# The per-row quantisation factors of the feed-forward input on VectorE, rewritten from two-column to one-column instructions, with the fq_v counts renumbered

A Trainium2 kernel in raw Bass, reviewed for correctness before it was run.

## The reference

~~~python
import numpy as np
import jax
import jax.numpy as jnp
def _softmax(x, axis=-1):
    return jax.nn.softmax(x, axis=axis)
def _gelu(x):
    return jax.nn.gelu(x, approximate=True)
def _silu(x):
    return jax.nn.silu(x)
def _sigmoid(x):
    return jax.nn.sigmoid(x)
def _layernorm(x, axis=-1, eps=1e-05):
    m = jnp.mean(x, axis=axis, keepdims=True)
    v = jnp.var(x, axis=axis, keepdims=True)
    return (x - m) / jnp.sqrt(v + eps)
def _scatter_add(tgt, idx, src, axis=0):
    return tgt.at[idx].add(src)
def _segment_sum(src, seg, n):
    return jax.ops.segment_sum(src, seg, n)
kernel_name = 'mk_decoder_postln_d1_seqx_r4_1c386c'
def setup_inputs(seed: int=0):
    np.random.seed(seed)
    _w = jnp.asarray
    def _rec_inputs():
        import jax
        import jax.numpy as jnp
        _rk = jax.random.key(seed)
        x = -0.0002928 + 1 * jax.random.normal(jax.random.fold_in(_rk, 1), (16, 256, 256), jnp.float32)
        _lenS = 256 - jax.random.randint(jax.random.fold_in(_rk, 7), (16,), 0, max(1, 256 // 4) + 1, jnp.int32)
        _lenS2 = 256 - jax.random.randint(jax.random.fold_in(_rk, 8), (16,), 0, max(1, 256 // 4) + 1, jnp.int32)
        _ctx_1024P = jax.random.normal(jax.random.fold_in(_rk, 11), (16, 16, 256), jnp.float32)
        _ctx_1024c = jax.random.dirichlet(jax.random.fold_in(_rk, 511), 0.3 * jnp.ones((16,), jnp.float32), (16, 256))
        _ctx_1024t = jnp.einsum('bsk,bkd->bsd', _ctx_1024c, _ctx_1024P)
        _ctx_1024t = _ctx_1024t * jax.lax.rsqrt(jnp.mean(jnp.square(_ctx_1024t)) + 1e-12) * 0.953939
        ctx_1024 = -1.39393e-06 + 0.999914 * (_ctx_1024t + 0.3 * jax.random.normal(jax.random.fold_in(_rk, 611), (16, 256, 256), jnp.float32))
        return (x, ctx_1024)
    x, ctx_1024 = _rec_inputs()
    def _L0_attn_setup():
        import jax, jax.numpy as jnp
        import numpy as np
        D_MODEL = 256
        NHEAD = 16
        MAX_LEN = 512
        B, L = (2, 512)
        key = jax.random.key(seed)
        ks = jax.random.split(key, 6)
        s = 0.02
        inp = {'queries': jax.random.normal(ks[0], (B, L, D_MODEL), dtype=jnp.float32), 'Wq': jax.random.normal(ks[1], (D_MODEL, D_MODEL), dtype=jnp.float32) * s, 'bq': jnp.zeros((D_MODEL,), dtype=jnp.float32), 'Wk': jax.random.normal(ks[2], (D_MODEL, D_MODEL), dtype=jnp.float32) * s, 'bk': jnp.zeros((D_MODEL,), dtype=jnp.float32), 'Wv': jax.random.normal(ks[3], (D_MODEL, D_MODEL), dtype=jnp.float32) * s, 'bv': jnp.zeros((D_MODEL,), dtype=jnp.float32), 'Wo': jax.random.normal(ks[4], (D_MODEL, D_MODEL), dtype=jnp.float32) * s, 'bo': jnp.zeros((D_MODEL,), dtype=jnp.float32)}
        m = jnp.arange(2 * MAX_LEN - 1, dtype=jnp.float32)
        pb_row = -jnp.abs(MAX_LEN - 1 - m) / MAX_LEN
        inp['pos_bias'] = jnp.tile(pb_row[None, :], (NHEAD, 1))
        return inp
    _L0_attn_all = _L0_attn_setup()
    _L0_attn_in = {k: v for k, v in _L0_attn_all.items() if k in ('Wq', 'bq', 'Wk', 'bk', 'Wv', 'bv', 'Wo', 'bo', 'pos_bias')}
    del _L0_attn_all
    def _L0_xattn_setup():
        import jax, jax.numpy as jnp
        import numpy as np
        B, S, H, NH = (2, 512, 256, 4)
        DH = H // NH
        EPS = 1e-06
        def _parallel_stabilized(qh, kh, vh, ig, fg):
            log_fg = jax.nn.log_sigmoid(fg)
            cs = jnp.cumsum(log_fg, axis=2)
            ltr = jnp.tril(jnp.ones((qh.shape[2], qh.shape[2]), dtype=bool))
            log_fg_mat = jnp.where(ltr, cs - jnp.swapaxes(cs, 2, 3), -jnp.inf)
            log_D = log_fg_mat + jnp.swapaxes(ig, 2, 3)
            max_log_D = jnp.max(log_D, axis=-1, keepdims=True)
            D = jnp.exp(log_D - max_log_D)
            qk = jnp.einsum('bhsd,bhtd->bhst', qh, kh) / jnp.sqrt(jnp.float32(DH))
            C = qk * D
            normalizer = jnp.maximum(jnp.abs(jnp.sum(C, axis=-1, keepdims=True)), jnp.exp(-max_log_D))
            return jnp.einsum('bhst,bhtd->bhsd', C / (normalizer + EPS), vh)
        key = jax.random.key(seed)
        ks = jax.random.split(key, 6)
        q = jax.random.normal(ks[0], (B, S, H), dtype=jnp.float32)
        k = jax.random.normal(ks[1], (B, S, H), dtype=jnp.float32)
        v = jax.random.normal(ks[2], (B, S, H), dtype=jnp.float32)
        igate_kernel = jax.random.normal(ks[3], (3 * H, NH), dtype=jnp.float32) * 0.02
        fgate_kernel = jax.random.normal(ks[4], (3 * H, NH), dtype=jnp.float32) * 0.02
        igate_bias = jax.random.normal(ks[5], (NH,), dtype=jnp.float32) * 0.1
        fgate_bias = jnp.linspace(3.0, 6.0, NH, dtype=jnp.float32)
        outnorm_scale = jnp.ones((H,), dtype=jnp.float32)
        return {'q': q, 'k': k, 'v': v, 'igate_kernel': igate_kernel, 'igate_bias': igate_bias, 'fgate_kernel': fgate_kernel, 'fgate_bias': fgate_bias, 'outnorm_scale': outnorm_scale}
    _L0_xattn_all = _L0_xattn_setup()
    _L0_xattn_in = {k: v for k, v in _L0_xattn_all.items() if k in ('igate_kernel', 'igate_bias', 'fgate_kernel', 'fgate_bias', 'outnorm_scale')}
    del _L0_xattn_all
    def _L0_ffn_setup():
        import jax, jax.numpy as jnp
        import numpy as np
        HIDDEN = 256
        INNER = 1024
        def _weight_quant(w):
            scale = 1.0 / jnp.clip(jnp.mean(jnp.abs(w)), 1e-05)
            wq = jnp.clip(jnp.round(w * scale), -1.0, 1.0) / scale
            return w + jax.lax.stop_gradient(wq - w)
        def _act_quant(x):
            scale = 127.0 / jnp.clip(jnp.max(jnp.abs(x), axis=-1, keepdims=True), 1e-05)
            xq = jnp.clip(jnp.round(x * scale), -128.0, 127.0) / scale
            return x + jax.lax.stop_gradient(xq - x)
        def _bitlinear(x, w):
            return jnp.einsum('bsi,oi->bso', _act_quant(x), _weight_quant(w))
        key = jax.random.key(seed)
        k0, k1, k2, k3 = jax.random.split(key, 4)
        x = jax.random.normal(k0, (4, 512, HIDDEN), dtype=jnp.float32)
        w_gate = jax.random.normal(k1, (INNER, HIDDEN), dtype=jnp.float32) / np.sqrt(HIDDEN)
        w_up = jax.random.normal(k2, (INNER, HIDDEN), dtype=jnp.float32) / np.sqrt(HIDDEN)
        w_down = jax.random.normal(k3, (HIDDEN, INNER), dtype=jnp.float32) / np.sqrt(INNER)
        return {'x': x, 'w_gate': w_gate, 'w_up': w_up, 'w_down': w_down}
    _L0_ffn_all = _L0_ffn_setup()
    _L0_ffn_in = {k: v for k, v in _L0_ffn_all.items() if k in ('w_gate', 'w_up', 'w_down')}
    del _L0_ffn_all
    return {'x': x, 'ctx_1024': ctx_1024, 'L0_attn_Wq': _L0_attn_in['Wq'], 'L0_attn_bq': _L0_attn_in['bq'], 'L0_attn_Wk': _L0_attn_in['Wk'], 'L0_attn_bk': _L0_attn_in['bk'], 'L0_attn_Wv': _L0_attn_in['Wv'], 'L0_attn_bv': _L0_attn_in['bv'], 'L0_attn_Wo': _L0_attn_in['Wo'], 'L0_attn_bo': _L0_attn_in['bo'], 'L0_attn_pos_bias': _L0_attn_in['pos_bias'], 'L0_xattn_igate_kernel': _L0_xattn_in['igate_kernel'], 'L0_xattn_igate_bias': _L0_xattn_in['igate_bias'], 'L0_xattn_fgate_kernel': _L0_xattn_in['fgate_kernel'], 'L0_xattn_fgate_bias': _L0_xattn_in['fgate_bias'], 'L0_xattn_outnorm_scale': _L0_xattn_in['outnorm_scale'], 'L0_ffn_w_gate': _L0_ffn_in['w_gate'], 'L0_ffn_w_up': _L0_ffn_in['w_up'], 'L0_ffn_w_down': _L0_ffn_in['w_down']}
def reference(x, ctx_1024, L0_attn_Wq, L0_attn_bq, L0_attn_Wk, L0_attn_bk, L0_attn_Wv, L0_attn_bv, L0_attn_Wo, L0_attn_bo, L0_attn_pos_bias, L0_xattn_igate_kernel, L0_xattn_igate_bias, L0_xattn_fgate_kernel, L0_xattn_fgate_bias, L0_xattn_outnorm_scale, L0_ffn_w_gate, L0_ffn_w_up, L0_ffn_w_down):
    import jax
    import jax.numpy as jnp
    def _L0_attn_ref(queries, Wq, bq, Wk, bk, Wv, bv, Wo, bo, pos_bias):
        import jax, jax.numpy as jnp
        import numpy as np
        D_MODEL = 256
        NHEAD = 16
        MAX_LEN = 512
        B, L = (2, 512)
        Bq, L1, D = queries.shape
        L2 = L1
        H = NHEAD
        Dh = D // H
        q = queries @ Wq.T + bq
        k = queries @ Wk.T + bk
        v = queries @ Wv.T + bv
        q = q.reshape(Bq, L1, H, Dh).transpose(0, 2, 1, 3)
        k = k.reshape(Bq, L2, H, Dh).transpose(0, 2, 1, 3)
        v = v.reshape(Bq, L2, H, Dh).transpose(0, 2, 1, 3)
        idx = jnp.arange(L1)[:, None] - jnp.arange(L2)[None, :] + (L2 - 1)
        attn_mask = pos_bias[:, idx]
        scale = 1.0 / jnp.sqrt(jnp.asarray(Dh, dtype=q.dtype))
        scores = jnp.einsum('bhqd,bhkd->bhqk', q, k) * scale + attn_mask[None]
        attn = jax.nn.softmax(scores, axis=-1)
        heads = jnp.einsum('bhqk,bhkd->bhqd', attn, v)
        out = heads.transpose(0, 2, 1, 3).reshape(Bq, L1, D)
        return out @ Wo.T + bo
    def _L0_xattn_ref(q, k, v, igate_kernel, igate_bias, fgate_kernel, fgate_bias, outnorm_scale):
        import jax, jax.numpy as jnp
        import numpy as np
        B, S, H, NH = (2, 512, 256, 4)
        DH = H // NH
        EPS = 1e-06
        def _parallel_stabilized(qh, kh, vh, ig, fg):
            log_fg = jax.nn.log_sigmoid(fg)
            cs = jnp.cumsum(log_fg, axis=2)
            ltr = jnp.tril(jnp.ones((qh.shape[2], qh.shape[2]), dtype=bool))
            log_fg_mat = jnp.where(ltr, cs - jnp.swapaxes(cs, 2, 3), -jnp.inf)
            log_D = log_fg_mat + jnp.swapaxes(ig, 2, 3)
            max_log_D = jnp.max(log_D, axis=-1, keepdims=True)
            D = jnp.exp(log_D - max_log_D)
            qk = jnp.einsum('bhsd,bhtd->bhst', qh, kh) / jnp.sqrt(jnp.float32(DH))
            C = qk * D
            normalizer = jnp.maximum(jnp.abs(jnp.sum(C, axis=-1, keepdims=True)), jnp.exp(-max_log_D))
            return jnp.einsum('bhst,bhtd->bhsd', C / (normalizer + EPS), vh)
        Bq, Sq, Hq = q.shape
        x = jnp.concatenate([q, k, v], axis=-1)
        ig = x @ igate_kernel + igate_bias
        fg = x @ fgate_kernel + fgate_bias
        ig = jnp.transpose(ig, (0, 2, 1))[..., None]
        fg = jnp.transpose(fg, (0, 2, 1))[..., None]
        qh = jnp.transpose(q.reshape(Bq, Sq, NH, DH), (0, 2, 1, 3))
        kh = jnp.transpose(k.reshape(Bq, Sq, NH, DH), (0, 2, 1, 3))
        vh = jnp.transpose(v.reshape(Bq, Sq, NH, DH), (0, 2, 1, 3))
        h = _parallel_stabilized(qh, kh, vh, ig, fg)
        mean = jnp.mean(h, axis=-1, keepdims=True)
        var = jnp.mean((h - mean) ** 2, axis=-1, keepdims=True)
        h_norm = (h - mean) * jax.lax.rsqrt(var + 1e-05)
        h_norm = h_norm * outnorm_scale.reshape(1, NH, 1, DH)
        out = jnp.transpose(h_norm, (0, 2, 1, 3)).reshape(Bq, Sq, Hq)
        return out
    def _L0_ffn_ref(x, w_gate, w_up, w_down):
        import jax, jax.numpy as jnp
        import numpy as np
        HIDDEN = 256
        INNER = 1024
        def _weight_quant(w):
            scale = 1.0 / jnp.clip(jnp.mean(jnp.abs(w)), 1e-05)
            wq = jnp.clip(jnp.round(w * scale), -1.0, 1.0) / scale
            return w + jax.lax.stop_gradient(wq - w)
        def _act_quant(x):
            scale = 127.0 / jnp.clip(jnp.max(jnp.abs(x), axis=-1, keepdims=True), 1e-05)
            xq = jnp.clip(jnp.round(x * scale), -128.0, 127.0) / scale
            return x + jax.lax.stop_gradient(xq - x)
        def _bitlinear(x, w):
            return jnp.einsum('bsi,oi->bso', _act_quant(x), _weight_quant(w))
        gate = jax.nn.silu(_bitlinear(x, w_gate))
        up = _bitlinear(x, w_up)
        return _bitlinear(gate * up, w_down)
    x = _layernorm(x + _L0_attn_ref(x, L0_attn_Wq, L0_attn_bq, L0_attn_Wk, L0_attn_bk, L0_attn_Wv, L0_attn_bv, L0_attn_Wo, L0_attn_bo, L0_attn_pos_bias), axis=-1)
    x = _layernorm(x + _L0_xattn_ref(x, ctx_1024, ctx_1024, L0_xattn_igate_kernel, L0_xattn_igate_bias, L0_xattn_fgate_kernel, L0_xattn_fgate_bias, L0_xattn_outnorm_scale), axis=-1)
    x = _layernorm(x + _L0_ffn_ref(x, L0_ffn_w_gate, L0_ffn_w_up, L0_ffn_w_down), axis=-1)
    return x
_drawn_inputs = setup_inputs
def setup_inputs(seed=0):
    import zlib
    import numpy as np
    out = dict(_drawn_inputs(seed))
    spreads = {'L0_attn_bq': (0.0, 0.8),
     'L0_attn_bk': (0.0, 0.8),
     'L0_attn_bv': (0.0, 0.1),
     'L0_attn_bo': (0.0, 0.1),
     'L0_xattn_outnorm_scale': (1.0, 0.2)}
    factors = {'L0_attn_Wq': 8.0,
     'L0_attn_Wk': 8.0,
     'L0_attn_Wv': 7.395,
     'L0_attn_pos_bias': 8.0,
     'L0_xattn_igate_bias': 8.0}
    for name, (base, spread) in spreads.items():
        noise = np.random.default_rng([zlib.crc32(name.encode()), seed]).standard_normal(out[name].shape)
        drawn = base * np.exp(spread * noise) if base else spread * noise
        out[name] = jnp.asarray(drawn.astype(out[name].dtype))
    for name, factor in factors.items():
        out[name] = (out[name] * factor).astype(out[name].dtype)
    return out
~~~

## The kernel before

This version passed the check below.

Parts that the change does not touch are left out, as marked.

~~~python
import concourse.bass as bass
import concourse.mybir as mybir
from contextlib import ExitStack
F32 = mybir.dt.float32
BF16 = mybir.dt.bfloat16
ALU = mybir.AluOpType
ACT = mybir.ActivationFunctionType
AX = mybir.AxisListType
B, S, D = 16, 256, 256
NH, DH = 16, 16
XH, XD = 4, 64
FI = 1024
P = 128
TT = S // P
KT = D // P
FT = FI // P
NG, GH = 4, 4
LEAD = 4
NEG_LEAD = 2
POOL_HEADS = (2, 5, 7, 10, 12)
RING = 8
MAGIC = 12582912.0
LOW = -3.0e38
Q_PARTS = (0, 1, 0, 1, 2, 0)
K_PARTS = (0, 0, 1, 1, 0, 2)
KS_ROWS = DH * len(Q_PARTS)
# ... lines 27 to 36 left out
def build(nc, x, ctx, Wq, bq, Wk, bk, Wv, bv, Wo, bo, pos_bias, ig_w, ig_b, fg_w, fg_b, norm_w,
          w_gate, w_up, w_down, out):
    es = ExitStack()
    with es:
        def sb(name, shape, dt=F32):
            return es.enter_context(nc.sbuf_tensor(name, shape, dt))
        def sig(name, per_batch=1):
            return Signal(es.enter_context(nc.semaphore(name)), per_batch)
        ident = sb("ident", [P, P])
        ident_b = sb("ident_b", [P, P], BF16)
        magic = sb("magic", [P, 1])
        minus_half = sb("minus_half", [P, 8])
        bias = sb("bias", [P, NH, S + P])
        wqT, wkT, wvT, woT = (sb(n, [P, KT, D]) for n in ("wqT", "wkT", "wvT", "woT"))
# ... lines 51 to 60 left out
        w_inv = sb("w_inv", [P, 4])
        w_gu = sb("w_gu", [P, 4])
        xin = sb("xin", [P, 2, TT, D])
        xT = sb("xT", [P, KT, S])
# ... lines 65 to 100 left out
        x2 = sb("x2", [P, TT, D])
        fs = sb("fs", [P, 8, TT])
        xr = att
        xq = sb("xq", [P, TT, D], BF16)
# ... lines 105 to 115 left out
        tern = [hq[:, :, :].rearrange("p t i -> p (t i)"), th[:, :, :].rearrange("p a c -> p (a c)").bitcast(BF16),
                hq[:, :, :].rearrange("p t i -> p (t i)")]
        ones = cx[:, 0, D:D + XD]
        pb = [es.enter_context(nc.psum_tensor(n, [P, 512], F32))
              for n in ("pS0", "pS1", "pT0", "pT1", "pO", "pA", "pB", "pC")]
        pS, pT, pO, shared = pb[0:2], pb[2:4], pb[4], pb[5:8]
        g_set = sig("g_set")
        d_w = [sig(f"d_w{i}") for i in range(4)]
        d_bias = [sig(f"d_bias{i}") for i in range(4)]
        d_qk, d_gates, gb_neg = sig("d_qk"), sig("d_gates"), sig("gb_neg")
        d_rows = [sig(f"d_rows{i}") for i in range(3)]
        d_wf, d_wt = sig("d_wf"), [sig(f"d_wt{i}") for i in range(3)]
        ws_v, wm_ps, wi_v, wr_a, wt_v, w_set = (sig("ws_v"), sig("wm_ps"), sig("wi_v", 2), sig("wr_a"), sig("wt_v"),
                                                sig("w_set"))
        gw_set = sig("gw_set")
        v_set = sig("v_set")
        p_set = sig("p_set")
        x_in = sig("x_in", 16)
        pj_xT = sig("pj_xT")
        mm_out = sig("mm_out", 16)
        xT_sb = sig("xT_sb")
        pj_q, pj_k, pj_v = sig("pj_q"), sig("pj_k"), sig("pj_v")
        q_f, k_f = sig("q_f"), sig("k_f")
        v_sb = sig("v_sb")
        split, k_first = sig("split", 8), sig("k_first")
        stack = sig("stack", 16 * 12)
        s_ps = sig("s_ps", NH)
        s_mx = sig("s_mx", NH * TT)
        neg_a, neg_g = sig("neg_a", NH - len(POOL_HEADS)), sig("neg_g", NH)
        t_ps, p_sb = sig("t_ps", NH), sig("p_sb", NH)
        o_ps, o_sb = sig("o_ps", NG), sig("o_sb", NG)
        ott, att_v, attT_ps, attT_sb = sig("ott", 2), sig("att_v", 4), sig("attT_ps"), sig("attT_sb")
        xb_in, xb_g = sig("xb_in", 16), sig("xb_g")
        wo_ps, ln1, x1_a = sig("wo_ps"), sig("ln1", 5), sig("x1_a", TT)
        rs_e = [sig(f"rs_e{i}", TT) for i in range(3)]
        rs_g = [sig(f"rs_g{i}") for i in range(3)]
        rs_s = [sig(f"rs_s{i}", TT) for i in range(3)]
        c_in = sig("c_in", 16 * TT)
        cxT_ps, cxT_sb, x1T_ps, x1T_sb = sig("cxT_ps"), sig("cxT_sb"), sig("x1T_ps"), sig("x1T_sb")
        gp_ps, gp_sb = sig("gp_ps"), sig("gp_sb")
        gt_ps, gt_a, mb_in = sig("gt_ps"), sig("gt_a", 5), sig("mb_in", 16)
        cs_v, am_g, mm_v, ar_v = sig("cs_v"), sig("am_g"), sig("mm_v"), sig("ar_v")
        am_ps, am_a = sig("am_ps"), sig("am_a", 2)
        d_sel, qk_ps, d_sb, c_sb, cv_ps, cv_sb = (sig("d_sel", XH), sig("qk_ps", XH), sig("d_sb", 2 * XH),
                                                 sig("c_sb", XH), sig("cv_ps", XH), sig("cv_sb", XH))
        gn_v, gn_g, ln2, x2_a = sig("gn_v", 16), sig("gn_g", 3), sig("ln2", 4), sig("x2_a", TT)
        nm_v, yc_v = sig("nm_v", 3), sig("yc_v")
        fq_v, xr_a, xq_g = sig("fq_v", 6), sig("xr_a", TT), sig("xq_g")
        xq_ps, xq_sb = sig("xq_ps"), sig("xq_sb")
        g_ps, u_ps, th_a, h_v = sig("g_ps", 4), sig("u_ps", 4), sig("th_a", 4), sig("h_v", 8)
        hs_v, hr_a, hq_g = sig("hs_v", 10), sig("hr_a", 2), sig("hq_g", 2)
        hq_in = [sig(f"hq_in{t}", 16) for t in range(TT)]
        y_ps, y_v, ln3, out_g = sig("y_ps", 2), sig("y_v", 2), sig("ln3", 4), sig("out_g")
        o_out = sig("o_out", 16)
        freed = {
            "xT": (xT_sb, 1), "q": (q_f, 1), "k": (k_f, 1), "v": (v_sb, 1), "ott0": (att_v, 3), "ott1": (att_v, 4),
            "attT": (attT_sb, 1), "wo": (ln1, 1), "cxT": (cxT_sb, 1), "x1T": (x1T_sb, 1), "gp": (gp_sb, 1),
            "gates": (gt_a, 3), "am": (am_a, 2), "qk0": (c_sb, 1), "qk1": (c_sb, 2), "qk2": (c_sb, 3), "qk3": (c_sb, 4),
            "cv0": (cv_sb, 1), "cv1": (cv_sb, 2), "cv2": (cv_sb, 3), "cv3": (cv_sb, 4), "xqT": (xq_sb, 1),
            "g0": (h_v, 1), "u0": (h_v, 2), "g1": (h_v, 3), "u1": (h_v, 4), "g2": (h_v, 5), "u2": (h_v, 6),
            "g3": (h_v, 7), "u3": (h_v, 8), "y0": (y_v, 1), "y1": (y_v, 2), "wm": (wi_v, 1),
        }
        leases, banks = [], {}
        def live(batch):
            return not isinstance(batch, int) or 0 <= batch < B
        def lease(eng, name, batch):
            if len(leases) >= len(shared):
                other, n = leases[-len(shared)]
                signal, k = freed[other]
                eng.wait_ge(signal.sem, signal.at(n, k))
            banks[name, batch] = shared[len(leases) % len(shared)]
            leases.append((name, batch))
            return banks[name, batch]
        def bank_of(name, batch):
            return banks[name, batch]
        block = es.enter_context(nc.Block())
        mrows = nc.dram_tensor("mrows", (XH, S), F32, kind="Internal").ap()
        def split_at(n, k):
            return split.at(n, k) - (4 if n > 0 else 0)
        G_ALL, G_IDENT, G_GATES = 13, 4, 6
        V_QK, V_BIAS, V_VO = 4, 5, 9
        @block.tensor
        def _(pe):
            def weight_turned(k):
                i, t = k // KT, k % KT
                if t == 0:
                    pe.wait_ge(d_w[i].sem, 16)
                if k >= 4:
                    pe.wait_ge(v_set.sem, k - 3)
                for o in range(KT):
                    ins = pe.transpose(pb[k % 4][:, o * P:o * P + P],
                                       wst[:, i * 512 + o * D + t * P:i * 512 + o * D + t * P + P], ident[:])
                ins.then_inc(p_set.sem, 1)
            def weight_mean(i):
                bank = lease(pe, "wm", i)
# ... lines 211 to 253 left out
            def values(b, g, par):
                if not live(b):
                    return
                G = b * NG + g
# ... lines 258 to 433 left out
            def rows_turned(f):
                if not live(f):
                    return
                bank = lease(pe, "xqT", f)[:, :].bitcast(BF16)
                pe.wait_ge(xq_g.sem, xq_g.at(f, 1))
                transposes(bank, xq[:, :, :], ident_b[:], xq_ps)
            def begin():
# ... lines 441 to 821 left out
        def _(pool):
# ... lines 823 to 832 left out
            step(pool.memset(fold[:], 0.0))
            step(pool.memset(minus_half[:], -0.5))
            step(pool.memset(magic[:], MAGIC))
            for i in range(2):
# ... lines 837 to 839 left out
            def rstd(batch, which):
# ... lines 841 to 843 left out
                if which < 2:
                    wait(pool, (x1_a, x2_a)[which], batch - 1, TT)
                pool.tensor_tensor(rs[:, which, :], ve[:, which, :], minus_half[:, 0:TT], ALU.pow)\
                    .then_inc(rs_g[which].sem, 1)
            def split_high(n, which):
# ... lines 849 to 875 left out
            def quantised_rows(f):
                if not live(f):
                    return
                pool.wait_ge(xr_a.sem, xr_a.at(f, TT))
                wait(pool, xq_ps, f - 1, 1)
                pool.tensor_scalar(xq[:], xr[:], 1.0, -MAGIC, ALU.mult, ALU.add).then_inc(xq_g.sem, 1)
            def inner_quantised(f, t):
                if not live(f):
# ... lines 884 to 902 left out
            def head_rstd(f):
# ... lines 904 to 906 left out
                pool.tensor_tensor(nrm[:, 7, :, :], nrm[:, 5, :, :],
                                   minus_half[:, 0:TT * XH].rearrange("p (t h) -> p t h", t=TT), ALU.pow)\
                    .then_inc(gn_g.sem, 1)
            r, z = slice(64, 64 + XH), slice(0, XH)
# ... lines 911 to 1088 left out
        def _(act):
# ... lines 1090 to 1098 left out
            def exponentials(b, s):
# ... lines 1100 to 1102 left out
                if s % GH == 0:
                    G = b * NG + s // GH - 1
# ... lines 1105 to 1143 left out
                wait(act, am_g, c - 1, 1)
                bank = bank_of("gates", c)
                act.activation(sp[r, :], bank[r, 0:S], ACT.Abs, bias=gate_b[r, :]).then_inc(gt_a.sem, 1)
                act.activation(gt[0:XH, :], bank[0:XH, 0:S], ACT.Identity, bias=gate_b[0:XH, :]).then_inc(gt_a.sem, 1)
                act.activation(gt[r, :], bank[r, 0:S], ACT.Relu, bias=gate_nb[r, :], scale=-1.0).then_inc(gt_a.sem, 1)
                act.wait_ge(gt_a.sem, gt_a.at(c, 1))
                act.activation(sp[r, :], sp[r, :], ACT.Exp, scale=-1.0).then_inc(gt_a.sem, 1)
            def gate_logs(c):
                if not live(c):
                    return
                act.wait_ge(gt_a.sem, gt_a.at(c, 4))
                act.activation(sp[r, :], sp[r, :], ACT.Ln, bias=1.0).then_inc(gt_a.sem, 1)
            def exponents(c, par):
                if not live(c):
                    return
                act.wait_ge(am_ps.sem, am_ps.at(c, 1))
                wait(act, d_sb, c - 1, 2 * XH)
                view = bank_of("am", c)[:, 0:2 * P].rearrange("p (t r) -> p t r", t=TT)
                act.activation(aT[:, :, :], view[:, :, 0:XH], ACT.Copy).then_inc(am_a.sem, 1)
                wait(act, nm_v, c - 2, 1)
                act.activation(emT[:, par, :, :], view[:, :, 64:64 + XH], ACT.Exp, scale=-1.0)\
                    .then_inc(am_a.sem, 1)
            def attention_copy(c):
                if not live(c):
                    return
                act.wait_ge(attT_ps.sem, attT_ps.at(c, 1))
                wait(act, qk_ps, c - 1, XH)
                act.activation(flat(attT[:, :, :]), bank_of("attT", c)[:, :], ACT.Copy).then_inc(attT_sb.sem, 1)
            def ctx_copy(c):
                if not live(c):
                    return
                act.wait_ge(cxT_ps.sem, cxT_ps.at(c, 1))
                wait(act, qk_ps, c - 1, XH)
                act.activation(flat(cxT[:, :, :]), bank_of("cxT", c)[:, :], ACT.Copy).then_inc(cxT_sb.sem, 1)
            def normed(batch, which, par):
                if not live(batch):
                    return
                o, y, signal = ((x1[:, par, :, :], y1, x1_a), (x2, y2, x2_a))[which]
                wait(act, rs_s[which], batch, TT)
                if which == 1:
                    wait(act, y_v, batch - 1, TT)
                for t in range(TT):
                    act.activation(o[:, t, :], y[:, t, :], ACT.Identity, bias=shift[:, which, t:t + 1],
                                   scale=rs[:, which, t:t + 1]).then_inc(signal.sem, 1)
            def quantised(f):
                if not live(f):
                    return
                act.wait_ge(fq_v.sem, fq_v.at(f, 4))
                if live(f + 1):
                    wait(act, attT_ps, f + 1, 1)
                for t in range(TT):
                    act.activation(xr[:, t, :], x2[:, t, :], ACT.Identity, bias=magic[:, :], scale=fs[:, 3, t:t + 1])\
                        .then_inc(xr_a.sem, 1)
            def x1_copy(c):
                if not live(c):
                    return
                act.wait_ge(x1T_ps.sem, x1T_ps.at(c, 1))
                act.wait_ge(wo_ps.sem, wo_ps.at(c, 1))
                act.activation(flat(x1T[:, :, :]), bank_of("x1T", c)[:, :], ACT.Copy).then_inc(x1T_sb.sem, 1)
            def rows_copy(f):
                if not live(f):
                    return
                act.wait_ge(xq_ps.sem, xq_ps.at(f, 1))
                wait(act, u_ps, f - 1, 4)
                act.activation(flat(xqT[:, :, :]), bank_of("xqT", f)[:, :].bitcast(BF16)[:, 0:2 * S], ACT.Copy)\
                    .then_inc(xq_sb.sem, 1)
            def mem_out(c, hh):
                if not live(c):
                    return
                act.wait_ge(cv_ps.sem, cv_ps.at(c, hh + 1))
                if hh == 0:
                    wait(act, yc_v, c - 1, 1)
                act.activation(cv[:, :, hh, :], bank_of(f"cv{hh}", c)[:, 0:S].rearrange("p (t d) -> p t d", t=TT)
                               [:, :, 0:XD + 1], ACT.Copy).then_inc(cv_sb.sem, 1)
            def x_copy(n):
                if not live(n):
                    return
                act.wait_ge(pj_xT.sem, pj_xT.at(n, 1))
                wait(act, pj_v, n - 1, 1)
                act.activation(flat(xT[:, :, :]), bank_of("xT", n)[:, :], ACT.Copy).then_inc(xT_sb.sem, 1)
            def q_copy(n):
                if not live(n):
                    return
                if n == 0:
                    act.wait_ge(v_set.sem, V_BIAS)
                act.wait_ge(pj_q.sem, pj_q.at(n, 1))
                if n > 0:
                    act.wait_ge(split.sem, split_at(n - 1, 4))
                for m in range(KT):
                    ins = act.activation(qk_f[:, 0, m, :], bank_of("q", n)[:, m * S:m * S + S], ACT.Identity,
                                         bias=bqk[:, 0, m:m + 1], scale=DH ** -0.5)
                ins.then_inc(q_f.sem, 1)
            def k_copy(n):
                if not live(n):
                    return
                act.wait_ge(pj_k.sem, pj_k.at(n, 1))
                if n == 1:
                    act.wait_ge(k_first.sem, 4)
                elif n > 1:
                    act.wait_ge(split.sem, split_at(n - 1, 8))
                for m in range(KT):
                    ins = act.activation(qk_f[:, 1, m, :], bank_of("k", n)[:, m * S:m * S + S], ACT.Identity,
                                         bias=bqk[:, 1, m:m + 1], scale=1.0)
                ins.then_inc(k_f.sem, 1)
            def weight_round(i):
                act.wait_ge(wi_v.sem, 2 * i + 2)
                act.activation(stage, stage, ACT.Identity, bias=magic[:, :], scale=w_inv[:, i:i + 1]).then_inc(wr_a.sem, 1)
            def gate_tanh(f, i):
                if not live(f):
                    return
                act.wait_ge(g_ps.sem, g_ps.at(f, i + 1))
                if f == 0 and i == 0:
                    act.wait_ge(d_wt[1].sem, 16)
                if i == 0:
                    act.wait_ge(fq_v.sem, fq_v.at(f, 6))
                    wait(act, y_ps, f - 1, TT)
                wait(act, h_v, f, 2 * i - 3) if i >= 2 else wait(act, h_v, f - 1, 2 * i + 5)
                act.activation(th[:, i % 2, :], bank_of(f"g{i}", f)[:, :], ACT.Tanh, scale=fs[:, 5, i // 2:i // 2 + 1])\
                    .then_inc(th_a.sem, 1)
            def scaled(f, t):
                if not live(f):
                    return
                act.wait_ge(hs_v.sem, hs_v.at(f, 5 * t + 5))
                act.activation(h[:, t, :], h[:, t, :], ACT.Identity, bias=magic[:, :], scale=hs[:, 4, t:t + 1])\
                    .then_inc(hr_a.sem, 1)
            def begin():
                x_copy(0); q_copy(0); k_copy(0); weight_round(0); x_copy(1); k_copy(1); q_copy(1); negated(0, 0)
                negated(0, 1); weight_round(1); x_copy(2); exponentials(0, 0); negated(0, 3); negated(0, 4)
                exponentials(0, 1); exponentials(0, 2); exponentials(0, 3); exponentials(0, 4); negated(0, 6)
                negated(0, 8); exponentials(0, 5); exponentials(0, 6); heads_copy(0, 0); exponentials(0, 7)
                exponentials(0, 8); negated(0, 9); heads_copy(0, 1); exponentials(0, 9); negated(0, 11)
                negated(0, 13); exponentials(0, 10); negated(0, 14); k_copy(2); exponentials(0, 11)
                exponentials(0, 12); q_copy(2); negated(0, 15); exponentials(0, 13); exponentials(0, 14)
                exponentials(0, 15); negated(1, 0); heads_copy(0, 2); heads_copy(0, 3); negated(1, 1); negated(1, 3)
            def from_batch_1():
                exponentials(1, 0); exponentials(1, 1); negated(1, 4); attention_copy(0); exponentials(1, 2)
                weight_round(2); exponentials(1, 3); exponentials(1, 4); ctx_copy(0); negated(1, 6); negated(1, 8)
                normed(0, 0, 0); exponentials(1, 5); x1_copy(0); x_copy(3); gate_copy(0); exponentials(1, 6)
                negated(1, 9); gate_rows(0); gate_logs(0); exponentials(1, 7); negated(1, 11); k_copy(3)
                exponentials(1, 8); heads_copy(1, 0); q_copy(3); exponentials(1, 9); exponentials(1, 10)
                negated(1, 13); negated(1, 14); negated(1, 15); heads_copy(1, 1); exponentials(1, 11)
                exponentials(1, 12); exponents(0, 0); mem_late(0, 0); mem_weights(0, 0); mem_late(0, 1)
                exponentials(1, 13); mem_weights(0, 1); mem_late(0, 2); heads_copy(1, 2); mem_weights(0, 2)
                exponentials(1, 14); exponentials(1, 15); mem_late(0, 3); mem_weights(0, 3); mem_out(0, 0)
                negated(2, 0); negated(2, 1); heads_copy(1, 3); negated(2, 3); mem_out(0, 1); negated(2, 4)
                mem_out(0, 2); mem_out(0, 3); attention_copy(1)
            def from_batch_2():
                exponentials(2, 0); exponentials(2, 1); negated(2, 6); negated(2, 8); negated(2, 9)
                exponentials(2, 2); exponentials(2, 3); exponentials(2, 4); ctx_copy(1); exponentials(2, 5)
                normed(1, 0, 1); x1_copy(1); exponentials(2, 6); exponentials(2, 7); gate_copy(1); x_copy(4)
                negated(2, 11); gate_rows(1); gate_logs(1); heads_copy(2, 0); normed(0, 1, 0); exponentials(2, 8)
                quantised(0); k_copy(4); exponentials(2, 9); q_copy(4); rows_copy(0); exponentials(2, 10)
                exponents(1, 1); exponentials(2, 11); gate_tanh(0, 0); heads_copy(2, 1); gate_tanh(0, 1)
                negated(2, 13); negated(2, 14); mem_late(1, 0); exponentials(2, 12); mem_weights(1, 0)
                mem_late(1, 1); mem_weights(1, 1); negated(2, 15); exponentials(2, 13); gate_tanh(0, 2)
                heads_copy(2, 2); mem_out(1, 0); exponentials(2, 14); exponentials(2, 15); negated(3, 0)
                mem_out(1, 1); gate_tanh(0, 3); mem_late(1, 2); mem_weights(1, 2); mem_late(1, 3); mem_weights(1, 3)
                heads_copy(2, 3); negated(3, 1); scaled(0, 0); negated(3, 3); negated(3, 4)
            def from_batch_3():
                exponentials(3, 0); attention_copy(2); mem_out(1, 2); mem_out(1, 3); exponentials(3, 1)
                exponentials(3, 2); negated(3, 6); scaled(0, 1); exponentials(3, 3); exponentials(3, 4); ctx_copy(2)
                exponentials(3, 5); exponentials(3, 6); normed(2, 0, 0); negated(3, 8); negated(3, 9); x1_copy(2)
# ... lines 1306 to 1494 left out
        def _(dve):
# ... lines 1496 to 1525 left out
            def scaled_bias(i):
                dve.wait_ge(d_qk.sem, 16 * 2)
                step(dve.tensor_scalar(bqk[:, 0, :], bqk[:, 0, :], DH ** -0.5, None, ALU.mult))
            def gate_weights(c):
                dve.wait_ge(d_gates.sem, 16 * 4)
# ... lines 1531 to 1539 left out
            def weight_inverse(i):
                dve.wait_ge(wm_ps.sem, i + 1)
                dve.tensor_scalar(w_mean[:, i:i + 1], bank_of("wm", i)[:, 0:1], 1.0 / (FI * D), 1e-5, ALU.mult, ALU.max)\
                    .then_inc(wi_v.sem, 1)
                dve.wait_ge(wi_v.sem, 2 * i + 1)
                dve.reciprocal(w_inv[:, i:i + 1], w_mean[:, i:i + 1]).then_inc(wi_v.sem, 1)
            def weight_signs(i):
# ... lines 1547 to 1549 left out
                if i == 2:
                    dve.wait_ge(d_wt[0].sem, 16)
                dve.tensor_scalar(tern[i], stage, -1.0, None, ALU.max).then_inc(wt_v.sem, 1)
            def weight_scales(i):
                dve.wait_ge(wi_v.sem, 6)
                dve.tensor_scalar(w_gu[:, 0:1], w_mean[:, 0:1], 0.5 / 127, None, ALU.mult).then_inc(w_set.sem, 1)
                dve.tensor_scalar(w_gu[:, 2:3], w_mean[:, 2:3], 1.0 / 127, None, ALU.mult).then_inc(w_set.sem, 1)
                dve.wait_ge(w_set.sem, 1)
                dve.scalar_tensor_tensor(w_gu[:, 1:2], w_gu[:, 0:1], 1.0 / 127, w_mean[:, 1:2], ALU.mult, ALU.mult)\
                    .then_inc(w_set.sem, 1)
                dve.tensor_scalar(w_gu[:, 3:4], w_gu[:, 0:1], -2.0, None, ALU.mult).then_inc(w_set.sem, 1)
                dve.wait_ge(w_set.sem, 4)
            def biased(b, s, t):
# ... lines 1563 to 1571 left out
                dve.tensor_tensor_reduce(out=sc[:, s % RING, t, :], in0=pS[s % 2][:, t * S:t * S + S],
                                         in1=bias[:, s, t * P:t * P + S][:, ::-1], scale=1.0, scalar=LOW, op0=ALU.add,
                                         op1=ALU.max, accum_out=mx[:, s % RING, t:t + 1])\
                    .then_inc(s_mx.sem, 1)
            def row_stats(batch, which):
# ... lines 1577 to 1589 left out
            def row_eps(batch, which):
# ... lines 1591 to 1595 left out
                for t in range(TT):
                    dve.tensor_scalar(ve[:, which, t:t + 1], mv[:, which, t, 1:2], 1e-5, None, ALU.add)\
                        .then_inc(rs_e[which].sem, 1)
            def row_shift(batch, which):
# ... lines 1600 to 1613 left out
            def head_moments(f):
# ... lines 1615 to 1621 left out
                dve.tensor_tensor(hmv[:, 2, :, :], half(2, 0), half(2, 1), ALU.add).then_inc(gn_v.sem, 1)
                dve.scalar_tensor_tensor(nrm[:, 0, :, :], total, -1.0, total, ALU.mult, ALU.max).then_inc(gn_v.sem, 1)
            def head_spread(f):
                if not live(f):
# ... lines 1626 to 1634 left out
            def head_bound(f, par):
# ... lines 1636 to 1638 left out
                dve.wait_ge(gn_v.sem, gn_v.at(f, 12))
                dve.tensor_tensor(nrm[:, 1, :, :], nrm[:, 0, :, :], emT[:, par, :, :], ALU.max).then_inc(nm_v.sem, 1)
            def head_floor(f):
                if not live(f):
                    return
                dve.wait_ge(nm_v.sem, nm_v.at(f, 1))
                dve.scalar_tensor_tensor(nrm[:, 2, :, :], nrm[:, 1, :, :], 1e-6, nrm[:, 1, :, :], ALU.add, ALU.max)\
                    .then_inc(nm_v.sem, 1)
            def head_scale(f):
                if not live(f):
                    return
                dve.wait_ge(nm_v.sem, nm_v.at(f, 2))
                dve.scalar_tensor_tensor(nrm[:, 3, :, :], nrm[:, 2, :, :], 1e-5, nrm[:, 2, :, :], ALU.mult, ALU.mult)\
                    .then_inc(nm_v.sem, 1)
            def head_scaled(f):
                if not live(f):
                    return
                dve.wait_ge(nm_v.sem, nm_v.at(f, 3))
                dve.wait_ge(gn_v.sem, gn_v.at(f, 14))
                wait(dve, gn_g, f - 1, 1)
                dve.scalar_tensor_tensor(nrm[:, 5, :, :], hmv[:, 4, :, :], 1.0 / XD, nrm[:, 3, :, :], ALU.mult, ALU.add)\
                    .then_inc(gn_v.sem, 1)
            def per_head(a):
                return a.rearrange("p t h -> p (t h)").unsqueeze(2).to_broadcast([P, TT * XH, XD])
            def head_centred(f):
                if not live(f):
                    return
                dve.wait_ge(gn_v.sem, gn_v.at(f, 14))
                wait(dve, x2_a, f - 1, TT)
                dve.scalar_tensor_tensor(y2[:, :, :].rearrange("p t (h d) -> p (t h) d", h=XH), per_head(hmv[:, 0, :, :]), -0.5,
                                         cv[:, :, :, :].rearrange("p t h d -> p (t h) d")[:, :, 0:XD], ALU.mult,
                                         ALU.add).then_inc(yc_v.sem, 1)
            def head_norm(f):
                if not live(f):
                    return
                dve.wait_ge(gn_g.sem, gn_g.at(f, 1))
                dve.wait_ge(yc_v.sem, yc_v.at(f, 1))
                y = y2[:, :, :].rearrange("p t (h d) -> p (t h) d", h=XH)
                dve.tensor_tensor(y, y, per_head(nrm[:, 7, :, :]), ALU.mult).then_inc(gn_v.sem, 1)
            def row_max(f):
                if not live(f):
                    return
                dve.wait_ge(x2_a.sem, x2_a.at(f, TT))
                dve.tensor_reduce(fs[:, 0, :], x2[:], AX.X, ALU.max, apply_absolute_value=True).then_inc(fq_v.sem, 1)
            def row_max_bounded(f):
                if not live(f):
                    return
                dve.wait_ge(fq_v.sem, fq_v.at(f, 1))
                dve.scalar_tensor_tensor(fs[:, 1, :], fs[:, 0, :], 1e-5, fs[:, 0, :], ALU.max, ALU.max).then_inc(fq_v.sem, 1)
            def row_inverse(f):
                if not live(f):
                    return
                dve.wait_ge(fq_v.sem, fq_v.at(f, 2))
                dve.reciprocal(fs[:, 2, :], fs[:, 1, :]).then_inc(fq_v.sem, 1)
            def row_scale(f):
                if not live(f):
                    return
                dve.wait_ge(fq_v.sem, fq_v.at(f, 3))
                dve.scalar_tensor_tensor(fs[:, 3, :], fs[:, 2, :], -254.0, minus_half[:, 0:TT], ALU.mult, ALU.mult)\
                    .then_inc(fq_v.sem, 1)
            def row_factors(f):
                if not live(f):
                    return
                dve.wait_ge(fq_v.sem, fq_v.at(f, 2))
                wait(dve, th_a, f - 1, 4)
                dve.scalar_tensor_tensor(fs[:, 5, :], fs[:, 1, :], w_gu[:, 3:4], minus_half[:, 0:TT], ALU.mult, ALU.mult)\
                    .then_inc(fq_v.sem, 1)
                dve.scalar_tensor_tensor(fs[:, 4, :], fs[:, 1, :], w_gu[:, 1:2], fs[:, 1, :], ALU.mult, ALU.mult)\
                    .then_inc(fq_v.sem, 1)
            def gated(f, i):
                if not live(f):
                    return
                t, j = i // 2, i % 2
                dst = h[:, t, j * 512:j * 512 + 512]
                dve.wait_ge(th_a.sem, th_a.at(f, i + 1))
                wait(dve, hq_g, f - 1, t + 1)
                dve.scalar_tensor_tensor(dst, th[:, i % 2, :], 1.0, bank_of(f"g{i}", f)[:, :], ALU.add, ALU.mult)\
                    .then_inc(h_v.sem, 1)
            def gated_up(f, i):
                if not live(f):
                    return
                t, j = i // 2, i % 2
                dst = h[:, t, j * 512:j * 512 + 512]
                dve.wait_ge(h_v.sem, h_v.at(f, 2 * i + 1))
                dve.wait_ge(u_ps.sem, u_ps.at(f, i + 1))
                dve.tensor_tensor(dst, dst, bank_of(f"u{i}", f)[:, :], ALU.mult).then_inc(h_v.sem, 1)
            def inner_max(f, t):
                if not live(f):
                    return
                dve.wait_ge(h_v.sem, h_v.at(f, 4 * t + 4))
                dve.wait_ge(fq_v.sem, fq_v.at(f, 6))
                dve.tensor_reduce(hs[:, 0, t:t + 1], h[:, t, :], AX.X, ALU.max, apply_absolute_value=True)\
                    .then_inc(hs_v.sem, 1)
            def inner_bound(f, t):
                if not live(f):
                    return
                dve.wait_ge(hs_v.sem, hs_v.at(f, 5 * t + 1))
                dve.tensor_scalar(hs[:, 1, t:t + 1], hs[:, 0, t:t + 1], fs[:, 4, t:t + 1], 1e-5, ALU.mult, ALU.max)\
                    .then_inc(hs_v.sem, 1)
            def inner_scale(f, t):
                if not live(f):
                    return
                dve.wait_ge(hs_v.sem, hs_v.at(f, 5 * t + 2))
                dve.reciprocal(hs[:, 2, t:t + 1], hs[:, 1, t:t + 1]).then_inc(hs_v.sem, 1)
                dve.tensor_scalar(hs[:, 5, t:t + 1], hs[:, 1, t:t + 1], w_gu[:, 2:3], None, ALU.mult).then_inc(hs_v.sem, 1)
            def inner_factor(f, t):
                if not live(f):
                    return
                dve.wait_ge(hs_v.sem, hs_v.at(f, 5 * t + 3))
                wait(dve, hr_a, f - 1, t + 1)
                dve.tensor_scalar(hs[:, 4, t:t + 1], hs[:, 2, t:t + 1], 127.0, fs[:, 4, t:t + 1], ALU.mult, ALU.mult)\
                    .then_inc(hs_v.sem, 1)
            def ffn_residual(f, t):
                if not live(f):
                    return
                bank = bank_of(f"y{t}", f)
                dve.wait_ge(y_ps.sem, y_ps.at(f, t + 1))
                wait(dve, out_g, f - 1, 1)
                dve.wait_ge(hs_v.sem, hs_v.at(f, 5 * t + 4))
                dve.scalar_tensor_tensor(y3[:, t, :], bank[:, 0:D], hs[:, 5, t:t + 1], x2[:, t, :], ALU.mult, ALU.add)\
                    .then_inc(y_v.sem, 1)
            def mem_weights(c, hh):
                if not live(c):
                    return
                dve.wait_ge(qk_ps.sem, qk_ps.at(c, hh + 1))
                dve.wait_ge(d_sel.sem, d_sel.at(c, hh + 1))
                wait(dve, cv_ps, c, hh - 1) if hh >= 2 else wait(dve, cv_ps, c - 1, hh + 3)
                dve.scalar_tensor_tensor(cT[:, hh % 2, :], bank_of(f"qk{hh}", c)[:, 0:3 * P], XD ** -0.5, mb[:, hh, :],
                                         ALU.mult, ALU.mult).then_inc(c_sb.sem, 1)
            r, z = slice(64, 64 + XH), slice(0, XH)
            def forget_sums(c):
                if not live(c):
                    return
                dve.wait_ge(gt_a.sem, gt_a.at(c, 5))
                wait(dve, am_g, c - 1, 1)
                dve.tensor_tensor_scan(cs[:, :], gt[r, :], sp[r, :], 0.0, ALU.add, ALU.add).then_inc(cs_v.sem, 1)
            def running_max(c):
                if not live(c):
                    return
                dve.wait_ge(am_g.sem, am_g.at(c, 1))
                wait(dve, mm_out, c - 1, 16)
                dve.tensor_tensor_scan(mm[:, :], am[z, :], am[z, :], LOW, ALU.max, ALU.max).then_inc(mm_v.sem, 1)
            def max_rows(c):
                if not live(c):
# ... lines 1783 to 1793 left out
            def attention_out(c, t):
                if not live(c):
                    return
                wait(dve, attT_ps, c - 1, 1)
                wait(dve, xq_g, c - 2, 1)
                bank = bank_of(f"ott{t}", c)[:, :].rearrange("p (h r) -> p h r", h=NH)
                dve.wait_ge(att_v.sem, att_v.at(c, t + 1))
# ... lines 1801 to 2127 left out
_INS = ["x", "ctx_1024", "L0_attn_Wq", "L0_attn_bq", "L0_attn_Wk", "L0_attn_bk", "L0_attn_Wv", "L0_attn_bv",
# ... lines 2129 to 2131 left out
def kernel(**inputs):
# ... lines 2133 to 2138 left out
    for name in _INS:
        a = _np.ascontiguousarray(inputs[name])
        arrays[f"in_{name}"] = a
        args.append(nc.dram_tensor(f"in_{name}", a.shape, _mybir.dt.from_np(a.dtype), kind="ExternalInput").ap())
    args.append(nc.dram_tensor("out", (B, S, D), _mybir.dt.float32, kind="ExternalOutput").ap())
# ... lines 2144 to 2147 left out
~~~

## The change

The change computes the row bound, row scale and two combined factors of the feed-forward quantisation with `tensor_scalar` on one `[P, 1]` column of `fs` at a time. Before, one `scalar_tensor_tensor` covered both columns. This drops the use of `minus_half` as a dummy second tensor and writes 127.0 and -0.5 as plain immediates. Each batch now raises `fq_v` ten times instead of six, and every wait on it is renumbered to match.

~~~diff
--- before.py
+++ after.py
@@ -159,9 +159,9 @@
         d_sel, qk_ps, d_sb, c_sb, cv_ps, cv_sb = (sig("d_sel", XH), sig("qk_ps", XH), sig("d_sb", 2 * XH),
                                                  sig("c_sb", XH), sig("cv_ps", XH), sig("cv_sb", XH))
         gn_v, gn_g, ln2, x2_a = sig("gn_v", 16), sig("gn_g", 3), sig("ln2", 4), sig("x2_a", TT)
         nm_v, yc_v = sig("nm_v", 3), sig("yc_v")
-        fq_v, xr_a, xq_g = sig("fq_v", 6), sig("xr_a", TT), sig("xq_g")
+        fq_v, xr_a, xq_g = sig("fq_v", 10), sig("xr_a", TT), sig("xq_g")
         xq_ps, xq_sb = sig("xq_ps"), sig("xq_sb")
         g_ps, u_ps, th_a, h_v = sig("g_ps", 4), sig("u_ps", 4), sig("th_a", 4), sig("h_v", 8)
         hs_v, hr_a, hq_g = sig("hs_v", 10), sig("hr_a", 2), sig("hq_g", 2)
         hq_in = [sig(f"hq_in{t}", 16) for t in range(TT)]
@@ -1187,9 +1187,9 @@
                                    scale=rs[:, which, t:t + 1]).then_inc(signal.sem, 1)
             def quantised(f):
                 if not live(f):
                     return
-                act.wait_ge(fq_v.sem, fq_v.at(f, 4))
+                act.wait_ge(fq_v.sem, fq_v.at(f, 6))
                 if live(f + 1):
                     wait(act, attT_ps, f + 1, 1)
                 for t in range(TT):
                     act.activation(xr[:, t, :], x2[:, t, :], ACT.Identity, bias=magic[:, :], scale=fs[:, 3, t:t + 1])\
@@ -1254,9 +1254,9 @@
                 act.wait_ge(g_ps.sem, g_ps.at(f, i + 1))
                 if f == 0 and i == 0:
                     act.wait_ge(d_wt[1].sem, 16)
                 if i == 0:
-                    act.wait_ge(fq_v.sem, fq_v.at(f, 6))
+                    act.wait_ge(fq_v.sem, fq_v.at(f, 10))
                     wait(act, y_ps, f - 1, TT)
                 wait(act, h_v, f, 2 * i - 3) if i >= 2 else wait(act, h_v, f - 1, 2 * i + 5)
                 act.activation(th[:, i % 2, :], bank_of(f"g{i}", f)[:, :], ACT.Tanh, scale=fs[:, 5, i // 2:i // 2 + 1])\
                     .then_inc(th_a.sem, 1)
@@ -1683,29 +1683,32 @@
             def row_max_bounded(f):
                 if not live(f):
                     return
                 dve.wait_ge(fq_v.sem, fq_v.at(f, 1))
-                dve.scalar_tensor_tensor(fs[:, 1, :], fs[:, 0, :], 1e-5, fs[:, 0, :], ALU.max, ALU.max).then_inc(fq_v.sem, 1)
+                for t in range(TT):
+                    dve.tensor_scalar(fs[:, 1, t:t + 1], fs[:, 0, t:t + 1], 1e-5, None, ALU.max).then_inc(fq_v.sem, 1)
             def row_inverse(f):
                 if not live(f):
                     return
-                dve.wait_ge(fq_v.sem, fq_v.at(f, 2))
+                dve.wait_ge(fq_v.sem, fq_v.at(f, 3))
                 dve.reciprocal(fs[:, 2, :], fs[:, 1, :]).then_inc(fq_v.sem, 1)
             def row_scale(f):
                 if not live(f):
                     return
+                dve.wait_ge(fq_v.sem, fq_v.at(f, 4))
+                for t in range(TT):
+                    dve.tensor_scalar(fs[:, 3, t:t + 1], fs[:, 2, t:t + 1], 127.0, None, ALU.mult).then_inc(fq_v.sem, 1)
+            def row_factors(f):
+                if not live(f):
+                    return
                 dve.wait_ge(fq_v.sem, fq_v.at(f, 3))
-                dve.scalar_tensor_tensor(fs[:, 3, :], fs[:, 2, :], -254.0, minus_half[:, 0:TT], ALU.mult, ALU.mult)\
-                    .then_inc(fq_v.sem, 1)
-            def row_factors(f):
-                if not live(f):
-                    return
-                dve.wait_ge(fq_v.sem, fq_v.at(f, 2))
                 wait(dve, th_a, f - 1, 4)
-                dve.scalar_tensor_tensor(fs[:, 5, :], fs[:, 1, :], w_gu[:, 3:4], minus_half[:, 0:TT], ALU.mult, ALU.mult)\
-                    .then_inc(fq_v.sem, 1)
-                dve.scalar_tensor_tensor(fs[:, 4, :], fs[:, 1, :], w_gu[:, 1:2], fs[:, 1, :], ALU.mult, ALU.mult)\
-                    .then_inc(fq_v.sem, 1)
+                for t in range(TT):
+                    dve.tensor_scalar(fs[:, 5, t:t + 1], fs[:, 1, t:t + 1], w_gu[:, 3:4], -0.5, ALU.mult, ALU.mult)\
+                        .then_inc(fq_v.sem, 1)
+                for t in range(TT):
+                    dve.tensor_scalar(fs[:, 4, t:t + 1], fs[:, 1, t:t + 1], w_gu[:, 1:2], fs[:, 1, t:t + 1], ALU.mult,
+                                      ALU.mult).then_inc(fq_v.sem, 1)
             def gated(f, i):
                 if not live(f):
                     return
                 t, j = i // 2, i % 2
@@ -1725,9 +1728,9 @@
             def inner_max(f, t):
                 if not live(f):
                     return
                 dve.wait_ge(h_v.sem, h_v.at(f, 4 * t + 4))
-                dve.wait_ge(fq_v.sem, fq_v.at(f, 6))
+                dve.wait_ge(fq_v.sem, fq_v.at(f, 10))
                 dve.tensor_reduce(hs[:, 0, t:t + 1], h[:, t, :], AX.X, ALU.max, apply_absolute_value=True)\
                     .then_inc(hs_v.sem, 1)
             def inner_bound(f, t):
                 if not live(f):
~~~

## The check

The check is the build for the chip, then a run in the instruction-level simulator with its race detector on. The run must end, and the outputs must be finite and agree with the reference within bounds. The ways it can end:

A. it passes
B. a data race: two accesses to the same memory (SBUF, PSUM or DRAM) that nothing orders, a PSUM bank conflict among them
C. a semaphore race: a wait that different increments can meet, or an increment or clear that is not ordered with a wait and can change what the wait sees
D. deadlock or hang: instructions wait on each other for ever, whether the build finds the cycle, the simulator stops, or the run times out
E. NaN or inf turns up in an output or on the way
F. wrong values: finite, but they differ from the reference by more than the check allows
G. a read of memory that was never written or still holds another tile's data, or an access out of bounds
H. the build refuses the kernel: no space, an operand or instruction that the hardware rules do not allow, or a check of the builder such as low-precision accumulation
I. the chip stops the program with an error

## The review, before the run

**Count of fq_v.** With TT = 2 the VectorE increments per batch are now:
- `row_max`: 1, reaching 1.
- `row_max_bounded`: 2, reaching 3.
- `row_inverse`: 1, reaching 4.
- `row_scale`: 2, reaching 6.
- `row_factors`: 2 + 2, reaching 10.

The declaration `sig("fq_v", 10)` agrees, so batch f starts at 10f and there is no drift over the 16 batches. The last value is 160.

**Waits against that count.**
- `row_max_bounded` waits for 1, which is `fs[:, 0]` written.
- `row_inverse` waits for 3, which is both columns of `fs[:, 1]`.
- `row_scale` waits for 4, which is the reciprocal in `fs[:, 2]`.
- `row_factors` waits for 3 and reads only `fs[:, 1]` and `w_gu`.
- `quantised` on ScalarE waits for 6, which is both columns of `fs[:, 3]`.
- `gate_tanh` and `inner_max` wait for 10, which covers `fs[:, 5]` and `fs[:, 4]`.

Each threshold is the last increment of its producer. The Trainium skill's VectorE page says that a same-engine read after write needs a semaphore, notably for a `[P, 1]` operand; every such pair here has one. The two instructions inside each new loop do not depend on each other.

**Call order.** The VectorE schedule is not shown. The new numbers need `row_scale` before `row_factors`, and so did the old ones: with `row_factors` first, the old wait for 4 in `quantised` could be met before `fs[:, 3]` existed. The earlier version passed with the race detector on, and the diff moves no call. All increments come from one in-order engine, so no other increment can meet these waits.

**Reuse across batches.**
- `fs[:, 3]` is read by ScalarE in `quantised(f-1)`. `row_max(f)` waits for `x2_a.at(f, TT)`, raised by `normed(f, 1, ...)`, which follows `quantised(f-1)` in the ScalarE order.
- `fs[:, 5]` is read by `gate_tanh`. `row_factors` keeps `wait(dve, th_a, f - 1, 4)` before both loops.
- `fs[:, 4]` is read only on VectorE by `inner_bound` and `inner_factor`. `inner_max` waits for 10 first, and `inner_bound` and `inner_factor` follow it through `hs_v`.
- `fs[:, 1]` is rewritten by `row_max_bounded(f)` after `row_factors(f-1)` has read it. `normed(f, 1, ...)` waits for `y_v` of f-1, which lies behind `inner_max(f-1)` and its wait for 10.

**Deadlock.** Each VectorE self-wait names increments issued earlier in the same queue. The two ScalarE waits name the same completion points as before, namely the end of `row_scale` and the end of `row_factors`. No new edge between engines appears.

**Operands.** All slices are fp32 SBUF, `[128, 1]`, starting at partition 0. `w_gu[:, 3:4]` with immediate -0.5 has the form already used in `inner_bound`. `fs[:, 4, t:t + 1]` takes two pointer scalars, `w_gu[:, 1:2]` and `fs[:, 1, t:t + 1]`. The skill's VectorE page allows two when they share a dtype, and both are fp32. A `None` second scalar with `ALU.max` is used in `weight_signs`.

**Uninitialised reads.** Both columns of every `fs` row that is read are written before their wait threshold. `weight_scales` sets `w_gu` and waits for `w_set` 4.

**Numerics.** max(m, 1e-5) is unchanged. `127.0` replaces -254 × -0.5, where the factor -0.5 is exact, so the scale is the same number. `fs[:, 5]` is still fs1 · w_gu3 · -0.5, and `fs[:, 4]` is still (fs1 · w_gu1) · fs1 in the same order. Values should agree bit for bit.

**Least trusted place.** A use of `fq_v` in an omitted line that still counts six per batch would be too weak a wait. All shown users are renumbered, and no omitted step appears to need `fs`. The two-pointer form in `row_factors` comes second, since no shown line already uses it.

A 0.93, B 0.02, C 0.01, D 0.01, E 0.003, F 0.01, G 0.005, H 0.01, I 0.002

Forecast: A

## The result

The version passed the check. It also gave the right result on a Trainium2 chip.

## Which parts matter

Each of these was run through the same check:

- the change without its part at lines 1258 to 1687 (from `act.wait_ge(fq_v.sem, fq_v.at(f, 6))`) of the kernel before: deadlocked ("DeadlockException: Deadlock detected! / simulate(): machine quiescent with 21 timeline(s) still parked — deadlock: /   core 0 I-10935: parked on SemWait { wait: SyncWait { sync_type: semaphore, id: 195, ant_name: Some("fq_v"), wait_mode: sem_ge_imm, wait_value: Some(3), wait_reg: None }, receive_overhead_ns: 7 }")
- the change without its part at lines 1696 to 1698 (from `dve.wait_ge(fq_v.sem, fq_v.at(f, 3))`) of the kernel before: failed with a data race ("RaceCondition: Single-core race (core 0) / READ(fs) without proper synchronization with prior op WRITE(fs) which is DVE instruction #297, but this READ is only synchronized with DVE instructions through #296. / Prior Instruction I-10936 : DVE Reciprocal wait:S[fq_v]>=3 out=[dt.float32@fs_set+4:[[16, 128], [1, 2]]] in=[dt.float32@fs_set+2:[[16, 128], [1, 2]]]  update:S[fq_v]++1")
- the change without its part at lines 1702 to 1729 (from `dve.wait_ge(fq_v.sem, fq_v.at(f, 2))`) of the kernel before: deadlocked ("DeadlockException: Deadlock detected! / simulate(): machine quiescent with 58 timeline(s) still parked — deadlock: /   core 0 I-10969: parked on SemWait { wait: SyncWait { sync_type: semaphore, id: 202, ant_name: Some("th_a"), wait_mode: sem_ge_imm, wait_value: Some(1), wait_reg: None }, receive_overhead_ns: 7 }")

## Why

**Counts.** With `TT = 2`, `row_max` brings `fq_v` to 1, `row_max_bounded` to 3, `row_inverse` to 4, `row_scale` to 6 and `row_factors` to 10. `sig("fq_v", 10)` states the same total, so the numbering does not drift from batch to batch. Each wait names the last increment of its producer: 3 before the reciprocal, 4 before `row_scale`, 3 before `row_factors`, 6 in `quantised`, 10 in `gate_tanh` and `inner_max`.

**row_max_bounded and row_inverse.** The two columns of `fs[:, 1, :]` now come from two instructions, and `dve.wait_ge(fq_v.sem, fq_v.at(f, 3))` covers both. The run that kept the old single-increment `row_max_bounded` (and the old 6 in `gate_tanh`) deadlocked. In the VectorE queue, `row_max` and `row_max_bounded` come first and now give only 2. `row_inverse` follows and waits for 3. The missing increment could come only from the reciprocal itself or from instructions behind it in the same queue. The parked I-10935 asks for 3, and the next run names the reciprocal I-10936 with one more instruction ahead of it, so the parked instruction is very probably the reciprocal.

**row_inverse and row_scale.** The `[P, 1]` loop reads `fs[:, 2, :]`, which the reciprocal writes on the same engine. `dve.wait_ge(fq_v.sem, fq_v.at(f, 4))` orders the two. The run with the old `row_scale`, whose wait for 3 is met before the reciprocal finishes, failed with a race. The tool names the reciprocal's write at `fs_set+4`, which is row 2 of `fs`, as not covered. Queue order on VectorE was therefore not accepted as an ordering.

**row_factors and its readers.** The run with the old two-increment `row_factors`, and the old 6 in `inner_max`, gives 1 + 2 + 1 + 2 + 2 = 8 in batch 0.
- `gate_tanh(0, 0)` on ScalarE waits for 10, so it never raises `th_a`.
- The printed waiter asks for `th_a` 1. Among the printed lines only `gated(0, 0)` does that, on VectorE.
- `gated(0, 0)` stands after `row_factors(0)` in the VectorE queue. Otherwise the full version would deadlock too.
- The two missing increments could come only from later batches, which the run did not reach.

**Reuse and numerics.** `row_factors` keeps `wait(dve, th_a, f - 1, 4)` before `fs[:, 5]` is overwritten. `normed(f, 1, ...)` waits for `y_v` of the batch before, and the feed-forward results behind `y_v` depend on that batch's `quantised` and `inner_max`. That protects the older rows of `fs`. The factor -0.5 is exact, so 127.0 stands for the old pair -254.0 and -0.5. The order of the two products for `fs[:, 4]` is unchanged.

**What is not settled.** These were not run one at a time:
- The declared 10 set back to 6.
- The wait in `quantised` left at 4. By the counts it would let ScalarE read `fs[:, 3]` before it is written.
- The wait in `row_inverse` left at 2. It would cover column 0 only.
- The wait in `gate_tanh` left at 6 with everything else new. It would be met before `fs[:, 5]` is written.

The runs compare outputs within bounds, so bit equality with the earlier version is reasoned, not measured.

## On a chip

The Trainium skill's VectorE page reports that, on silicon, a `[P, 1]` statistic taken with no semaphore as the per-partition scalar of the next VectorE instruction was read stale, so the self-waits here can matter on the chip as well as to the race detector. This version also gave the right result on a Trainium2 chip; nothing shown says how many chip runs that covers.

## The review in hindsight

The review was right. The deciding step was writing the running totals 1, 3, 4, 6, 10 and matching every wait to the last increment of its producer. The three partial runs break exactly that match. Its remark that a same-engine read after write needs a semaphore was borne out by the race on the reciprocal's row 2.

One argument is thinner than its wording. It protects `fs[:, 3]` by saying that `normed(f, 1, ...)` follows `quantised(f-1)` in the ScalarE order. The printed schedule shows `normed(0, 1, 0)` and `quantised(0)` but not the later batches. The wait on `y_v` in `normed`, which the review cites only for `fs[:, 1]`, covers this row too without relying on call order.

## What to carry to other kernels

When one instruction is split into several that each raise a semaphore, write out the new running total after every producer and check the declared per-batch count and every wait against it, on all engines. A wait left too low can show up as a race even between two VectorE instructions in one queue. A total left too low can show up as a deadlock, and the printed waiter may stand on another semaphore, as `th_a` did here for a shortage on `fq_v`.
